# A change to a kernel

A Trainium2 kernel in raw Bass. Each change is traced through the code before it is run; then its result is given, and at the end why.

## The inputs

From the reference program:

~~~python
kernel_name = 'mk_recurrent_d1_jaxref_r8_f6554f'
_drawn_inputs = setup_inputs
def setup_inputs(seed: int=0):
    np.random.seed(seed)
    _w = jnp.asarray
    def _L0_attn_setup():
        import jax, jax.numpy as jnp
        import numpy as np
        B, L, D = (2, 256, 256)
        H, G, E = (16, 4, 128)
        KV = H // G
        OUT = D
        key = jax.random.key(seed)
        ks = jax.random.split(key, 12)
        s_in = 1.0 / np.sqrt(D)
        s_o = 1.0 / np.sqrt(H * E)
        return {'x': jax.random.normal(ks[0], (B, L, D), jnp.float32), 'Wq': jax.random.normal(ks[1], (D, H * E), jnp.float32) * s_in, 'bq': jnp.zeros((H * E,), jnp.float32), 'Wk': jax.random.normal(ks[2], (D, KV * E), jnp.float32) * s_in, 'bk': jnp.zeros((KV * E,), jnp.float32), 'Wv': jax.random.normal(ks[3], (D, KV * E), jnp.float32) * s_in, 'bv': jnp.zeros((KV * E,), jnp.float32), 'Wo': jax.random.normal(ks[4], (H * E, OUT), jnp.float32) * s_o, 'bo': jnp.zeros((OUT,), jnp.float32), 'gamma': jnp.ones((OUT,), jnp.float32), 'beta': jnp.zeros((OUT,), jnp.float32)}
    _L0_attn_in = _L0_attn_setup()
    def _L0_ffn_setup():
        import jax, jax.numpy as jnp
        import numpy as np
        HIDDEN = 256
        INTER = 1024
        BATCH, LOCAL_SEQ = (2, 512)
        key = jax.random.key(seed)
        k1, k2, k3 = jax.random.split(key, 3)
        h_shard = jax.random.normal(k1, (BATCH, LOCAL_SEQ, HIDDEN), dtype=jnp.float32)
        w_gate_up = jax.random.normal(k2, (2 * INTER, HIDDEN), dtype=jnp.float32) * 0.02
        w_down = jax.random.normal(k3, (HIDDEN, INTER), dtype=jnp.float32) * 0.02
        return {'h_shard': h_shard, 'w_gate_up': w_gate_up, 'w_down': w_down}
    _L0_ffn_in = _L0_ffn_setup()
    _d = {'L0_attn_x': _L0_attn_in['x'], 'L0_attn_Wq': _L0_attn_in['Wq'], 'L0_attn_bq': _L0_attn_in['bq'], 'L0_attn_Wk': _L0_attn_in['Wk'], 'L0_attn_bk': _L0_attn_in['bk'], 'L0_attn_Wv': _L0_attn_in['Wv'], 'L0_attn_bv': _L0_attn_in['bv'], 'L0_attn_Wo': _L0_attn_in['Wo'], 'L0_attn_bo': _L0_attn_in['bo'], 'L0_attn_gamma': _L0_attn_in['gamma'], 'L0_attn_beta': _L0_attn_in['beta'], 'L0_ffn_w_gate_up': _L0_ffn_in['w_gate_up'], 'L0_ffn_w_down': _L0_ffn_in['w_down']}
    _x0 = _d['L0_attn_x']
    _d['L0_attn_x'] = jax.random.normal(jax.random.fold_in(jax.random.key(seed), 1), (4, 512, 256), dtype=_x0.dtype)
    del _x0
    return _d
def setup_inputs(seed=0):
    import zlib
    import numpy as np
    out = dict(_drawn_inputs(seed))
    spreads = {'L0_attn_bq': (0.0, 0.8),
     'L0_attn_bk': (0.0, 0.8),
     'L0_attn_bv': (0.0, 0.8),
     'L0_attn_bo': (0.0, 0.8),
     'L0_attn_gamma': (1.0, 0.6),
     'L0_attn_beta': (0.0, 0.8)}
    factors = {'L0_attn_Wq': 8.0,
     'L0_attn_Wk': 8.0,
     'L0_attn_Wv': 8.0,
     'L0_attn_Wo': 8.0,
     'L0_ffn_w_gate_up': 2.798}
    for name, (base, spread) in spreads.items():
        noise = np.random.default_rng([zlib.crc32(name.encode()), seed]).standard_normal(out[name].shape)
        drawn = base * np.exp(spread * noise) if base else spread * noise
        out[name] = jnp.asarray(drawn.astype(out[name].dtype))
    for name, factor in factors.items():
        out[name] = (out[name] * factor).astype(out[name].dtype)
    return out
~~~

## The kernel

This version passes the check below. Parts that the changes do not touch are left out, as marked.

~~~python
import math
from contextlib import ExitStack
import numpy as np
import concourse.bass as bass
from concourse import mybir
F32 = mybir.dt.float32
F32R = mybir.dt.float32r
ALU = mybir.AluOpType
ACT = mybir.ActivationFunctionType
P = 128
B, L, D = 4, 512, 256
H, KV, E = 16, 4, 128
G = H // KV
F = 1024
DC = D // P
FC = F // P
T = L // P
EPS = 1e-5
SCALE = 1.0 / math.sqrt(E)
MASK = -1e9 / SCALE
# ... lines 21 to 27 stand in the diff
t2.0 V o t2.1 Q0 p2.0 W t2.2 Q1 p2.1 Q2 p2.2
t1.0 Q3 o S3.0 t1.1 p1.0 S3.1 p1.1 S3.2
t0.0 S3.3 o S2.0 S2.1 p0.0 S2.2 S2.3
# ... lines 31 to 36 stand in the diff
PAIRS = KV * PAIRS_OF_KV
SCORES_ALL = UNITS * G
def kv_of(u):
    return u // T
def tile_of(u):
    return T - 1 - u % T
def segment(kv, last=False, text=SEGMENT):
    unit = None
    for word in text.split():
        kind, rest = word[0], word[1:]
        if kind in "KVWQS" and last:
            continue
        of = kv + 1 if kind in "KVWQS" else kv
        kind = kind.lower()
        if kind == "q":
            yield kind, of, int(rest)
        elif kind in "kvw":
            yield kind, of
        elif kind == "o":
            if unit:
                yield kind, unit - 1
        else:
            t, i = map(int, rest.split("."))
            u = of * T + T - 1 - t
            if kind == "t":
                unit = u
            yield kind, u, i
    if last:
        yield "o", unit
def proj_index(step):
# ... lines 67 to 91 stand in the diff
        return stack.enter_context(nc.sbuf_tensor(name, shape, dt))
    def pb(name, shape, stack=ctx):
        return stack.enter_context(nc.psum_tensor(name, shape, F32))
    def sem(name):
        return ctx.enter_context(nc.semaphore(name))
    def pair(name, shape, stack=ctx):
        return [sb(f"{name}_{part}", shape, F32R, stack) for part in ("hi", "lo")]
    def f32(ap):
        return ap.bitcast(F32)
    x_v = x.rearrange("b (t p) d -> b p t d", p=P)
    out_v = out.rearrange("b (t p) d -> b p t d", p=P)
    g_v = g_scratch.rearrange("b (t p) d -> b p t d", p=P)
    wq_s = pair("wq", [P, DC, H * E])
    wk_s = pair("wk", [P, DC, KV * E])
    wv_s = pair("wv", [P, DC, KV * E])
    wo_s = pair("wo", [P, H, D])
    xnT = pair("xnT", [P, DC, B * L])
    norm = sb("norm", [P, B * T, 2])
    bias = sb("bias", [P, H + 2 * KV])
# ... lines 111 to 131 stand in the diff
    kT = pair("kT", [P, L])
    vT = sb("vT", [P, L])
    v_s = [pair(f"v{i}", [P, T, E]) for i in range(2)]
    probs = [sb(f"probs{t}", [P, G, (t + 1) * P]) for t in range(T)]
    pT = [pair(f"pT{i}", [P, G * P]) for i in range(2)]
    cT = pair("cT", [P, G * P])
    y = sb("y", [P, T, D])
    least = sb("least", [P, UNITS, G])
    total = sb("total", [P, UNITS, G])
    inv = sb("inv", [P, UNITS, G])
    x_b = sb("x_b", [P, T, D])
    g_b = sb("g_b", [P, T, D])
    xn_b = sb("xn_b", [P, T, D])
    res = sb("res", [P, T, D])
    stats3 = sb("stats3", [P, T, 6])
    mv3 = sb("mv3", [P, T, 2])
    ve3 = sb("ve3", [P, T])
    rstd3 = sb("rstd3", [P, T])
# ... lines 150 to 156 stand in the diff
    proj_ps = [down_ps[:, 0, :], down_ps[:, 1, :]]
# ... lines 158 to 166 stand in the diff
        sem("gate_done"), sem("up_done"), sem("gate_silu"), sem("hid_made"), sem("hid_hi"), sem("hid_split"))
    down_done, g_made, g_stored = sem("down_done"), sem("g_made"), sem("g_stored")
    g_free = sem("g_free")
    proj_done, proj_hi, proj_split = sem("proj_done"), sem("proj_hi"), sem("proj_split")
    scores_done, masked, exp_done, inv_made, probs_made = (
        sem("scores_done"), sem("masked"), sem("exp_done"), sem("inv_made"), sem("probs_made"))
    probsT_done, probsT_hi, probsT_split = sem("probsT_done"), sem("probsT_hi"), sem("probsT_split")
    ctx_done, ctx_hi, ctx_split = sem("ctx_done"), sem("ctx_hi"), sem("ctx_split")
    y_done, y_added = sem("y_done"), sem("y_added")
    x_b_in, g_b_in, xn_b_made, gelu_done, res_made = (
        sem("x_b_in"), sem("g_b_in"), sem("xn_b_made"), sem("gelu_done"), sem("res_made"))
# ... lines 178 to 184 stand in the diff
    wk_v = wk.rearrange("(c p) n -> p c n", p=P)
    wv_v = wv.rearrange("(c p) n -> p c n", p=P)
    wo_v = wo.rearrange("(h p) n -> p h n", p=P)
    half = F // 2
    pieces = []
    def gate_up_cols(w, lo, c):
        return w[:, c, :].rearrange("p (g n) -> p g n", g=2)[:, :, lo:lo + half]
    for lo in (0, half):
# ... lines 193 to 199 stand in the diff
        pieces.append([(wq_v[:, c:c + 1, :], (0, H * E, 1), [w[:, c:c + 1, :] for w in wq_s])])
    for i in range(2):
# ... lines 202 to 209 stand in the diff
    def parts():
        n = 0
        for k, piece in enumerate(pieces):
            for _, at, dst in piece:
                yield n, k, at, dst
                n += 1
    def landed(eng, k):
        eng.wait_ge(raw_in[k % RAW_SLOTS], 16 * len(pieces[k]) + 16 * sum(
            len(pieces[i]) for i in range(k % RAW_SLOTS, k, RAW_SLOTS)))
    block = ctx.enter_context(nc.Block())
    @block.sync
    def _(sp):
        def load_piece(k):
# ... lines 223 to 232 stand in the diff
        load_piece(1)
# ... lines 234 to 247 stand in the diff
            sp.dma_start(g_v[b], g_out[:]).then_inc(g_stored, 16)
            sp.wait_ge(g_stored, 16 * b + 16)
            sp.sem_inc(g_free, 1)
        sp.wait_ge(down_done, B)
# ... lines 252 to 272 stand in the diff
            pool.wait_ge(gelu_done, b + 1)
            pool.wait_ge(xn_b_made, b + 1)
# ... lines 275 to 281 stand in the diff
            for i, (other, op) in enumerate(((over_tiles(gamma_row), ALU.mult), (over_tiles(beta_row), ALU.add),
                                             (g_b[:], ALU.mult))):
                nc.gpsimd.tensor_tensor(res[:], res[:], other, op).then_inc(pool_chain, 1)
                pool.wait_ge(pool_chain, b * 3 + 2 + i)
            nc.gpsimd.tensor_tensor(res[:], res[:], x_b[:], ALU.add).then_inc(out_made, 1)
        def steps(b, order, ends=()):
            done = 0
            for step in order:
                if step[0] == "s":
                    _, u, g = step
                    pool.wait_ge(inv_made, b * SCORES_ALL + u * G + g + 1)
                    p = probs[tile_of(u)][:, g, :]
                    nc.gpsimd.tensor_tensor(p, p, inv[:, u % UNITS, g:g + 1].to_broadcast([P, (tile_of(u) + 1) * P]),
                                            ALU.mult).then_inc(probs_made, 1)
                    done += 1
                for at, work in ends:
                    if step[0] == "s" and done == at:
                        work(b)
        steps(0, segment(-1, text=AHEAD))
        steps(0, segment(0))
        with pool.Fori(0, B - 1) as b:
            for kv in range(1, KV):
                steps(b, segment(kv))
# ... lines 305 to 342 stand in the diff
                    act.wait_ge(proj_done, b * PROJ_ALL + n + 1)
                    if step[0] == "k":
                        nc.scalar.activation(kT[0][:], proj_ps[n % 2], ACT.Identity,
                                             bias=bias[:, H + kv:H + kv + 1]).then_inc(proj_hi, 1)
                    elif step[0] == "q":
                        h = step[2] * KV + kv
                        nc.scalar.activation(qT[step[2]][0][:], proj_ps[n % 2], ACT.Identity,
                                             bias=bias[:, h:h + 1]).then_inc(proj_hi, 1)
                    else:
                        nc.scalar.activation(v_s[kv % 2][0][:].rearrange("p t e -> p (t e)"), proj_ps[n % 2],
                                             ACT.Copy).then_inc(proj_hi, 1)
                elif step[0] == "s":
                    _, u, g = step
                    p = probs[tile_of(u)][:, g, :]
                    act.wait_ge(masked, b * SCORES_ALL + u * G + g + 1)
                    nc.scalar.activation(p, p, ACT.Exp, bias=least[:, u % UNITS, g:g + 1], scale=-1.0,
                                         accum_out=total[:, u % UNITS, g:g + 1]).then_inc(exp_done, 1)
                elif step[0] == "t":
                    r = pair_index(*step[1:])
                    act.wait_ge(probsT_done, b * PAIRS + r + 1)
                    nc.scalar.activation(pT[r % 2][0][:], probsT_ps[r % 2], ACT.Copy).then_inc(probsT_hi, 1)
                elif step[0] == "p" and step[2] == tile_of(step[1]):
                    act.wait_ge(ctx_done, b * UNITS + step[1] + 1)
# ... lines 366 to 428 stand in the diff
                dve.wait_ge(probsT_hi, b * PAIRS + r + 1)
                hi, lo = pT[r % 2]
                nc.vector.tensor_tensor(lo[:], probsT_ps[r % 2], f32(hi[:]), ALU.subtract).then_inc(probsT_split, 1)
            elif step[0] in "kwq":
                n = proj_index(step)
                kv = step[1] % KV
                taken = n - (step[1] + (step[0] != "k")) + 1
                dve.wait_ge(proj_hi, b * (PROJ_ALL - KV) + taken)
                if step[0] == "w":
                    hi, lo = (w[:].rearrange("p t e -> p (t e)") for w in v_s[kv % 2])
                    nc.vector.tensor_tensor(lo, proj_ps[n % 2], f32(hi), ALU.subtract).then_inc(proj_split, 1)
                else:
                    h = H + kv if step[0] == "k" else step[2] * KV + kv
                    hi, lo = kT if step[0] == "k" else qT[step[2]]
                    nc.vector.scalar_tensor_tensor(lo[:], proj_ps[n % 2], bias[:, h:h + 1], f32(hi[:]),
                                                   ALU.add, ALU.subtract).then_inc(proj_split, 1)
            else:
                dve.wait_ge(ctx_hi, b * UNITS + step[1] + 1)
                hi, lo = cT
                nc.vector.tensor_tensor(lo[:], ctx_ps, f32(hi[:]), ALU.subtract).then_inc(ctx_split, 1)
        def xn_again(b):
            dve.wait_ge(x_b_in, 16 * b + 16)
            for t in range(T):
                at = norm[:, bass.ds(b * T + t, 1), :]
                last = nc.vector.tensor_scalar(xn_b[:, t, :], x_b[:, t, :], at[:, 0, 0:1], at[:, 0, 1:2],
                                               ALU.subtract, ALU.mult)
            last.then_inc(xn_b_made, 1)
        def statistics(b):
            dve.wait_ge(res_made, b + 1)
            for t in range(T):
                last = nc.vector.bn_stats(stats3[:, t, :], res[:, t, :])
            last.then_inc(stats3_done, 1)
            dve.wait_ge(stats3_done, b + 1)
            nc.vector.memset(ve3[:], EPS)
            for t in range(T):
                last = nc.vector.bn_aggr(mv3[:, t, :], stats3[:, t, :])
            last.then_inc(aggr3_done, 1)
            dve.wait_ge(aggr3_done, b + 1)
            nc.vector.tensor_tensor(ve3[:], mv3[:, :, 1], ve3[:], ALU.add).then_inc(var3_made, 1)
        def norm_again(b):
            dve.wait_ge(rstd3_made, b + 1)
            for t in range(T):
# ... lines 471 to 476 stand in the diff
                    _, u, g = step
                    t = tile_of(u)
                    n = u * G + g
                    dve.wait_ge(scores_done, b * SCORES_ALL + n + 1)
                    nc.vector.memset(total[:, u % UNITS, g:g + 1], 0.0)
                    nc.vector.tensor_tensor_reduce(
                        out=probs[t][:, g, :], in0=scores_ps[n % 2][:, 0:(t + 1) * P],
                        in1=mask[:, (T - 1 - t) * P:], scale=-SCALE, scalar=BIG, op0=ALU.add, op1=ALU.min,
                        accum_out=least[:, u % UNITS, g:g + 1]).then_inc(masked, 1)
                elif step[0] == "inv":
                    _, u, g = step
                    dve.wait_ge(exp_done, b * SCORES_ALL + u * G + g + 1)
                    nc.vector.reciprocal(inv[:, u % UNITS, g:g + 1], total[:, u % UNITS, g:g + 1]).then_inc(inv_made, 1)
                elif step[0] == "low":
                    low_part(step[1], b)
                elif step[0] == "v":
# ... lines 493 to 495 left out
                    nc.vector.tensor_scalar(vT[:], proj_ps[n % 2], bias[:, h:h + 1], None,
                                            ALU.add).then_inc(proj_split, 1)
                else:
                    u = step[1]
                    t = tile_of(u)
                    dve.wait_ge(y_done, b * UNITS + u + 1)
                    base = bo_row if kv_of(u) % KV == 0 else y[:, t, :]
                    nc.vector.tensor_tensor(y[:, t, :], y_ps, base, ALU.add).then_inc(y_added, 1)
                for at, work in ends:
                    if step == at:
                        work(b)
        def low_of(kv, *step):
            return "low", (step[0], kv, *step[1:])
        steps(0, segment(-1, text=AHEAD))
        steps(0, segment(0))
        with dve.Fori(0, B - 1) as b:
# ... lines 512 to 521 stand in the diff
            for i, (a, c) in enumerate(PASSES):
# ... lines 523 to 564 stand in the diff
            if n >= 2:
                pe.wait_ge(proj_split, b * PROJ_ALL + n - 1)
            if kind == "w":
                pe.wait_ge(proj_split, b * PROJ_ALL + proj_index(("v", kv)) + 1)
                for j in range(T):
                    last = nc.tensor.transpose(proj_ps[n % 2][:, j * P:(j + 1) * P], vT[:, j * P:(j + 1) * P], ident[:])
            else:
                w_s = {"k": wk_s, "v": wv_s, "q": wq_s}[kind]
                at = (step[2] * KV + kv % KV if kind == "q" else kv % KV) * E
                row = b + kv // KV
                for c in range(DC):
                    last = product(proj_ps[n % 2], [w[:, c, at:at + E] for w in w_s],
                                   [w[:, c, bass.ds(row * L, L)] for w in xnT], c == 0, c == DC - 1)
            last.then_inc(proj_done, 1)
# ... lines 579 to 587 left out
        def transposes(b, u, j):
# ... lines 589 to 593 left out
            for g in range(G):
                last = nc.tensor.transpose(probsT_ps[r % 2][:, g * P:(g + 1) * P],
                                           probs[tile_of(u)][:, g, j * P:(j + 1) * P], ident[:])
            last.then_inc(probsT_done, 1)
        def values(b, u, j):
            r = pair_index(u, j)
            pe.wait_ge(probsT_split, b * PAIRS + r + 1)
            if j == 0:
                pe.wait_ge(proj_split, b * PROJ_ALL + proj_index(("w", kv_of(u))) + 1)
                if u:
                    pe.wait_ge(ctx_split, b * UNITS + u)
            last = product(ctx_ps, [w[:, j, :] for w in v_s[kv_of(u) % 2]], [w[:] for w in pT[r % 2]],
                           j == 0, j == tile_of(u))
            if j == tile_of(u):
                last.then_inc(ctx_done, 1)
        def output(b, u):
            pe.wait_ge(ctx_split, b * UNITS + u + 1)
            if u:
                pe.wait_ge(y_added, b * UNITS + u)
            for g in range(G):
                last = product(y_ps, [w[:, g * P:(g + 1) * P] for w in cT], [w[:, g * KV + kv_of(u) % KV, :] for w in wo_s],
# ... lines 615 to 620 stand in the diff
                if step[0] in "kvwq":
                    project(b, step)
                elif step[0] == "s":
                    scores(b, *step[1:])
                elif step[0] == "t":
                    transposes(b, *step[1:])
                elif step[0] == "p":
                    values(b, *step[1:])
                else:
                    output(b, step[1])
# ... lines 631 to 636 left out
        for kv in range(1, KV):
# ... lines 638 to 670 left out
~~~

## The check

Each version is built for the chip and then run in the instruction-level simulator with its race detector on. The run must end, and the outputs must be finite and agree with the reference within bounds. A version can fail by a data race, a semaphore race, a deadlock, NaN or inf, wrong values, a read of memory that it has not written, or a refusal by the build. The simulator fills memory that was never written with NaN and refuses most reads of bytes that still belong to an earlier tile.

## Change 1, to the kernel above

~~~diff
--- before.py
+++ after.py
@@ -21,7 +21,8 @@
 BIG = 3.0e38
 PASSES = ((0, 1), (1, 0), (0, 0))
 PIECE = 2048
-INVERSE_LAG = 2
+EXP_LAG = (2, 2, 2, 2)
+INVERSE_LAG = (3, 3, 3, 3)
 RAW_SLOTS = 2
 SEGMENT = """
 t3.0 s1.0 o t3.1 s1.1 p3.0 s1.2 t3.2 s1.3 p3.1 s0.0 s0.1 t3.3 s0.2 p3.2 s0.3 K p3.3
@@ -31,6 +32,7 @@
 """
 AHEAD = "K V Q0 W Q1 Q2 Q3 S3.0 S3.1 S3.2 S3.3 S2.0 S2.1 S2.2 S2.3"
 UNITS = KV * T
+LAST = (KV - 1) * T
 PROJ_OF_KV = 3 + G
 PROJ_ALL = KV * PROJ_OF_KV
 PAIRS_OF_KV = T * (T + 1) // 2
@@ -67,25 +69,30 @@
     return step[1] * PROJ_OF_KV + ["k", "v", "q0", "w", "q1", "q2", "q3"].index(step[0] + "".join(map(str, step[2:])))
 def pair_index(u, j):
     return kv_of(u) * PAIRS_OF_KV + sum(tile + 1 for tile in range(tile_of(u) + 1, T)) + j
+def behind(steps, lag, i):
+    for j, x in enumerate(steps[:i]):
+        if x[0] == "s":
+            turn = min(j + lag[tile_of(x[1])], len(steps))
+            if turn == i:
+                yield x
+def scalar_steps(steps):
+    steps = list(steps)
+    for i in range(len(steps) + 1):
+        yield from behind(steps, EXP_LAG, i)
+        if i < len(steps) and steps[i][0] != "s":
+            yield steps[i]
 def vector_steps(steps):
     steps = list(steps)
-    order = []
-    for i, step in enumerate(steps):
-        before = [x for x in steps[max(0, i - INVERSE_LAG):i + 1] if x[0] == "s"]
+    for i in range(len(steps) + 1):
+        step = steps[i] if i < len(steps) else ("end",)
         if step[0] == "s":
-            order.append(("masked", *step[1:]))
-        takes_low = [x for x in steps[max(0, i - 1):i] if x[0] in "kwqt" or x[0] == "p" and x[2] == tile_of(x[1])]
-        order += [("low", x) for x in takes_low]
-        if i >= INVERSE_LAG and steps[i - INVERSE_LAG][0] == "s":
-            order.append(("inv", *steps[i - INVERSE_LAG][1:]))
-        if step[0] in "vo":
-            order.append(step)
-        assert step[0] != "t" or ("s", step[1], G - 1) not in before
-    tail = steps[-INVERSE_LAG:]
-    if tail[-1][0] in "kwqt" or tail[-1][0] == "p":
-        order.append(("low", tail[-1]))
-    order += [("inv", *x[1:]) for x in tail if x[0] == "s"]
-    return order
+            yield "masked", *step[1:]
+        before = steps[i - 1] if i else ("start",)
+        if before[0] in ("k", "w", "q", "t") or before[0] == "p" and before[2] == tile_of(before[1]):
+            yield "low", before
+        yield from (("inv", *x[1:]) for x in behind(steps, INVERSE_LAG, i))
+        if step[0] in ("v", "o"):
+            yield step
 def build(nc, x, wq, wk, wv, wo, wgu, wd, bqkv, rows, ident_in, mask_in, g_scratch, out):
     ctx = ExitStack()
     def sb(name, shape, dt=F32, stack=ctx):
@@ -111,21 +118,22 @@
     rowc = sb("rowc", [P, 3, D])
     ident = sb("ident", [P, P])
     mask = sb("mask", [P, L])
-    neghalf = sb("neghalf", [P, B * T])
+    neghalf = sb("neghalf", [P, T])
+    warm = sb("warm", [P, 1])
     bo_row, gamma_row, beta_row = (rowc[:, i, :] for i in range(3))
     early = ExitStack()
     wgu_s = pair("wgu", [P, DC, 2 * F], early)
     wd_s = pair("wd", [P, FC, D], early)
     raw = [sb(f"raw{i}", [P, PIECE], F32, early) for i in range(RAW_SLOTS)]
     first = ExitStack()
-    x_all = sb("x_all", [P, B, T, D], F32, first)
     xn = sb("xn", [P, 2, T, D], F32, first)
+    x_row = [sb(f"x_row{b}", [P, T, D], F32, first) for b in range(B)]
     stats1 = sb("stats1", [P, B * T, 6], F32, first)
     ve1 = sb("ve1", [P, B * T], F32, first)
     first.close()
+    hidT = [pair(f"hidT{i}", [P, L], early) for i in range(2)]
     gate = sb("gate", [P, 2, L], F32, early)
     hid = sb("hid", [P, 2, L], F32, early)
-    hidT = [pair(f"hidT{i}", [P, L], early) for i in range(2)]
     g_out = sb("g_out", [P, T, D], F32, early)
     early.close()
     qT = [pair(f"qT{g}", [P, L]) for g in range(G)]
@@ -150,7 +158,8 @@
     bank = [pb(f"bank{i}", [P, 4, P]) for i in range(4)]
     down_ps = pb("down_ps", [P, T, L])
     flat = [b[:].rearrange("p a n -> p (a n)") for b in bank]
-    xT_ps = [flat[0:2], flat[2:4]]
+    xT_ps = [flat[0:2], flat[2:4],
+             [down_ps[:, 0, :], down_ps[:, 1, :]], [down_ps[:, 2, :], down_ps[:, 3, :]]]
     gate_ps, up_ps = flat[0:2], flat[2:4]
     scores_ps = flat[0:2]
     probsT_ps = flat[2:4]
@@ -158,9 +167,10 @@
     ctx_ps = down_ps[:, 2, :]
     y_ps = down_ps[:, 3, 0:D]
     x_in = [sem(f"x_in{b}") for b in range(B)]
-    const_in = sem("const_in")
+    ident_loaded, const_in = sem("ident_loaded"), sem("const_in")
     raw_in = [sem(f"raw_in{i}") for i in range(RAW_SLOTS)]
-    ffn_hi, ffn_split, attn_hi, attn_split = sem("ffn_hi"), sem("ffn_split"), sem("attn_hi"), sem("attn_split")
+    ffn_hi, ffn_split_dve, ffn_split_pool = sem("ffn_hi"), sem("ffn_split_dve"), sem("ffn_split_pool")
+    attn_hi, attn_split = sem("attn_hi"), sem("attn_split")
     stats_done, aggr_done, var_made, rstd_made = sem("stats_done"), sem("aggr_done"), sem("var_made"), sem("rstd_made")
     xn_made, xT_done, xT_hi, xT_split = sem("xn_made"), sem("xT_done"), sem("xT_hi"), sem("xT_split")
     gate_done, up_done, gate_silu, hid_made, hid_hi, hid_split = (
@@ -178,7 +188,10 @@
     stats3_done, aggr3_done, var3_made, rstd3_made, z_made, out_made, out_stored, pool_chain = (
         sem("stats3_done"), sem("aggr3_done"), sem("var3_made"), sem("rstd3_made"), sem("z_made"),
         sem("out_made"), sem("out_stored"), sem("pool_chain"))
-    consts_set = sem("consts_set")
+    table_warm = sem("table_warm")
+    tile_gelu, tile_var, tile_root, tile_normed, tile_chain_pool, tile_chain_dve, tile_out_pool, tile_out_dve, tile_scaled = (
+        sem("tile_gelu"), sem("tile_var"), sem("tile_root"), sem("tile_normed"), sem("tile_chain_pool"),
+        sem("tile_chain_dve"), sem("tile_out_pool"), sem("tile_out_dve"), sem("tile_scaled"))
     wgu_v = wgu.rearrange("(c p) (g n) -> p c g n", p=P, g=2)
     wd_v = wd.rearrange("(c p) n -> p c n", p=P)
     wq_v = wq.rearrange("(c p) n -> p c n", p=P)
@@ -193,7 +206,8 @@
         pieces.append([(wgu_v[:, c, :, lo:lo + half], (c * 2 * half, 2 * half, 2),
                         [gate_up_cols(w, lo, c) for w in wgu_s]) for c in range(DC)])
         if lo == 0:
-            pieces.append([(wd_v, (0, FC * D, FC), [w[:, :, :] for w in wd_s])])
+            pieces.append([(wd_v[:, i:i + FC // 2, :], (i * D, FC // 2 * D, FC // 2),
+                            [w[:, i:i + FC // 2, :] for w in wd_s]) for i in (0, FC // 2)])
     pieces.append([(wk_v, (0, DC * KV * E, DC), [w[:, :, :] for w in wk_s]),
                    (wv_v, (DC * KV * E, DC * KV * E, DC), [w[:, :, :] for w in wv_s])])
     for c in range(DC):
@@ -202,8 +216,11 @@
         hs = slice(i * H // 2, (i + 1) * H // 2)
         pieces.append([(wo_v[:, hs, :], (0, H // 2 * D, H // 2), [w[:, hs, :] for w in wo_s])])
     FFN_PIECES = 3
+    DVE_PARTS = (0, 4, 5)
+    POOL_PARTS = (1, 2, 3)
     FFN_PARTS = sum(len(p) for p in pieces[:FFN_PIECES])
     ALL_PARTS = sum(len(p) for p in pieces)
+    POOL_TILE = 2
     def raw_view(k, at):
         start, width, n = at
         return raw[k % RAW_SLOTS][:, start:start + width].rearrange("p (a n) -> p a n", a=n)
@@ -223,10 +240,10 @@
             for src, at, _ in pieces[k]:
                 sp.dma_start(raw_view(k, at), src).then_inc(raw_in[k % RAW_SLOTS], 16)
         def load_tokens(b):
-            sp.dma_start(x_all[:, b], x_v[b]).then_inc(x_in[b], 16)
+            sp.dma_start(x_row[b][:], x_v[b]).then_inc(x_in[b], 16)
         load_tokens(0)
         load_tokens(1)
-        sp.dma_start(ident[:], ident_in).then_inc(const_in, 16)
+        sp.dma_start(ident[:], ident_in).then_inc(ident_loaded, 16)
         load_piece(0)
         load_tokens(2)
         load_tokens(3)
@@ -234,14 +251,9 @@
         sp.dma_start(mask[:], mask_in).then_inc(const_in, 16)
         sp.dma_start(bias[:], bqkv).then_inc(const_in, 16)
         sp.dma_start(rowc[:], rows).then_inc(const_in, 16)
-        done_parts = 0
-        for k in range(RAW_SLOTS, len(pieces)):
-            done_parts += len(pieces[k - RAW_SLOTS])
-            if k - RAW_SLOTS < FFN_PIECES:
-                sp.wait_ge(ffn_split, done_parts)
-            else:
-                sp.wait_ge(attn_split, done_parts - FFN_PARTS)
-            load_piece(k)
+        sp.wait_ge(ffn_split_dve, 1)
+        sp.wait_ge(ffn_split_pool, 1)
+        load_piece(2)
         sp.sem_inc(g_free, 1)
         for b in range(B):
             sp.wait_ge(g_made, b + 1)
@@ -252,21 +264,55 @@
         for b in range(B):
             sp.dma_start(x_b[:], x_v[b]).then_inc(x_b_in, 16)
             sp.dma_start(g_b[:], g_v[b]).then_inc(g_b_in, 16)
-            sp.wait_ge(out_made, b + 1)
-            sp.dma_start(out_v[b], res[:]).then_inc(out_stored, 16)
-            sp.wait_ge(out_stored, 16 * b + 16)
+            if b < B - 1:
+                sp.wait_ge(out_made, b + 1)
+                sp.dma_start(out_v[b], res[:]).then_inc(out_stored, 16)
+                sp.wait_ge(out_stored, 16 * b + 16)
+        for i, t in enumerate(reversed(range(T))):
+            if t == POOL_TILE:
+                sp.wait_ge(tile_out_pool, 1)
+            else:
+                sp.wait_ge(tile_out_dve, i + 1 - (t < POOL_TILE))
+            sp.dma_start(out_v[B - 1][:, t, :], res[:, t, :]).then_inc(out_stored, 16)
+        sp.wait_ge(out_stored, 16 * (B - 1 + T))
     @block.gpsimd
     def _(pool):
         nc.gpsimd.memset(neghalf[:], -0.5).then_inc(pool_chain, 1)
         pool.wait_ge(pool_chain, 1)
-        pool.wait_ge(var_made, 1)
-        nc.gpsimd.tensor_tensor(norm[:, :, 1], ve1[:], neghalf[:], ALU.pow).then_inc(rstd_made, 1)
+        def root1(b):
+            pool.wait_ge(var_made, b + 1)
+            nc.gpsimd.tensor_tensor(norm[:, b * T:(b + 1) * T, 1], ve1[:, b * T:(b + 1) * T], neghalf[:],
+                                    ALU.pow).then_inc(rstd_made, 1)
+        def ffn_low(part):
+            for n, k, at, (hi, lo) in parts():
+                if n == part:
+                    pool.wait_ge(ffn_hi, n + 1)
+                    nc.gpsimd.tensor_tensor(lo, raw_view(k, at), f32(hi), ALU.subtract).then_inc(ffn_split_pool, 1)
+        root1(0)
+        root1(1)
+        ffn_low(POOL_PARTS[0])
+        root1(2)
+        root1(3)
+        for part in POOL_PARTS[1:]:
+            ffn_low(part)
+        def load_piece(k):
+            for src, at, _ in pieces[k]:
+                pool.dma_start(raw_view(k, at), src).then_inc(raw_in[k % RAW_SLOTS], 16)
+        load_piece(FFN_PIECES)
+        pool.wait_ge(ffn_split_dve, len(DVE_PARTS))
+        load_piece(FFN_PIECES + 1)
+        done_parts = FFN_PARTS
         for n, k, at, (hi, lo) in parts():
             if k >= FFN_PIECES:
                 landed(pool, k)
                 nc.gpsimd.tensor_copy(hi, raw_view(k, at)).then_inc(attn_hi, 1)
                 pool.wait_ge(attn_hi, n - FFN_PARTS + 1)
                 nc.gpsimd.tensor_tensor(lo, raw_view(k, at), f32(hi), ALU.subtract).then_inc(attn_split, 1)
+                if n + 1 == done_parts + len(pieces[k]):
+                    done_parts = n + 1
+                    if k + RAW_SLOTS < len(pieces):
+                        pool.wait_ge(attn_split, done_parts - FFN_PARTS)
+                        load_piece(k + RAW_SLOTS)
         def over_tiles(row):
             return row.rearrange("p (a n) -> p a n", a=1).to_broadcast([P, T, D])
         def residual(b):
@@ -275,7 +321,7 @@
             nc.gpsimd.tensor_tensor(res[:], res[:], xn_b[:], ALU.add).then_inc(res_made, 1)
         def root(b):
             pool.wait_ge(var3_made, b + 1)
-            nc.gpsimd.tensor_tensor(rstd3[:], ve3[:], neghalf[:, 0:T], ALU.pow).then_inc(rstd3_made, 1)
+            nc.gpsimd.tensor_tensor(rstd3[:], ve3[:], neghalf[:], ALU.pow).then_inc(rstd3_made, 1)
         def output(b):
             pool.wait_ge(z_made, b + 1)
             pool.wait_ge(g_b_in, 16 * b + 16)
@@ -305,38 +351,72 @@
             steps(b, segment(KV), ((G, residual), (2 * G, root), (2 * G, output)))
         for kv in range(1, KV):
             steps(B - 1, segment(kv, last=kv == KV - 1))
-        for work in (residual, root, output):
-            work(B - 1)
+        for i, t in enumerate(reversed(range(T))):
+            if t == 0:
+                at = (slice(None), POOL_TILE)
+                pool.wait_ge(tile_normed, 1)
+                pool.wait_ge(g_b_in, 16 * B)
+                for n, (other, op) in enumerate(((gamma_row, ALU.mult), (beta_row, ALU.add), (g_b[at], ALU.mult))):
+                    nc.gpsimd.tensor_tensor(res[at], res[at], other, op).then_inc(tile_chain_pool, 1)
+                    pool.wait_ge(tile_chain_pool, n + 1)
+                nc.gpsimd.tensor_tensor(res[at], res[at], x_b[at], ALU.add).then_inc(tile_out_pool, 1)
+            pool.wait_ge(tile_var, i + 1)
+            nc.gpsimd.tensor_tensor(rstd3[:, t:t + 1], ve3[:, t:t + 1], neghalf[:, 0:1], ALU.pow).then_inc(tile_root, 1)
     @block.scalar
     def _(act):
-        def weight_hi(piece):
+        def ffn_high(*which):
             for n, k, at, (hi, lo) in parts():
-                if k == piece:
+                if n in which:
                     landed(act, k)
                     nc.scalar.activation(hi, raw_view(k, at), ACT.Copy).then_inc(ffn_hi, 1)
-        for b in range(B):
+        def xT_high(b):
             for c in range(DC):
                 act.wait_ge(xT_done, b * DC + c + 1)
-                nc.scalar.activation(xnT[0][:, c, b * L:(b + 1) * L], xT_ps[b % 2][c], ACT.Copy).then_inc(xT_hi, 1)
-            if b == 1:
-                weight_hi(0)
-        weight_hi(1)
-        weight_hi(2)
-        with act.Fori(0, B) as b:
-            for c in range(FC):
-                act.wait_ge(gate_done, b * FC + c + 1)
-                nc.scalar.activation(gate[:, c % 2], gate_ps[c % 2], ACT.Silu).then_inc(gate_silu, 1)
-                act.wait_ge(hid_made, b * FC + c + 1)
-                nc.scalar.activation(hidT[c % 2][0][:], hid[:, c % 2], ACT.Copy).then_inc(hid_hi, 1)
+                nc.scalar.activation(xnT[0][:, c, b * L:(b + 1) * L], xT_ps[b][c], ACT.Copy).then_inc(xT_hi, 1)
+        def gate_part(b, c):
+            act.wait_ge(gate_done, b * FC + c + 1)
+            nc.scalar.activation(gate[:, c % 2], gate_ps[c % 2], ACT.Silu).then_inc(gate_silu, 1)
+        def hid_high(b, c):
+            act.wait_ge(hid_made, b * FC + c + 1)
+            nc.scalar.activation(hidT[c % 2][0][:], hid[:, c % 2], ACT.Copy).then_inc(hid_hi, 1)
+        def silu_out(b):
             act.wait_ge(g_free, b + 1)
             act.wait_ge(down_done, b + 1)
             nc.scalar.activation(g_out[:], down_ps[:, :, 0:D], ACT.Silu).then_inc(g_made, 1)
+        act.wait_ge(table_warm, 1)
+        nc.scalar.activation(warm[:], warm[:], ACT.Silu).then_inc(table_warm, 1)
+        ffn_high(0, 1)
+        xT_high(0)
+        xT_high(1)
+        gate_part(0, 0)
+        ffn_high(2, 3)
+        xT_high(2)
+        xT_high(3)
+        hid_high(0, 0)
+        for c in range(1, FC):
+            gate_part(0, c)
+            hid_high(0, c)
+            if c == 1:
+                ffn_high(4, 5)
+        with act.Fori(1, B) as b:
+            gate_part(b, 0)
+            silu_out(b - 1)
+            for c in range(FC):
+                if c:
+                    gate_part(b, c)
+                hid_high(b, c)
+        silu_out(B - 1)
         def gelu(b):
             act.wait_ge(x_b_in, 16 * b + 16)
             act.wait_ge(y_added, b * UNITS + UNITS)
             nc.scalar.activation(res[:], y[:], ACT.Gelu).then_inc(gelu_done, 1)
-        def steps(b, order, gelu_behind=None):
-            for step in order:
+        def tile_gelu_of(u):
+            act.wait_ge(x_b_in, 16 * B)
+            act.wait_ge(y_added, (B - 1) * UNITS + u + 1)
+            t = tile_of(u)
+            nc.scalar.activation(res[:, t, :], y[:, t, :], ACT.Gelu).then_inc(tile_gelu, 1)
+        def steps(b, order, gelu_behind=None, tiles_behind=None):
+            for step in scalar_steps(order):
                 if step[0] in "kwq":
                     n = proj_index(step)
                     kv = step[1] % KV
@@ -366,63 +446,84 @@
                     nc.scalar.activation(cT[0][:], ctx_ps, ACT.Copy).then_inc(ctx_hi, 1)
                 if step == gelu_behind:
                     gelu(b)
+                if tiles_behind and step in tiles_behind:
+                    tile_gelu_of(tiles_behind[step])
         steps(0, segment(-1, text=AHEAD))
         steps(0, segment(0))
         with act.Fori(0, B - 1) as b:
             for kv in range(1, KV):
                 steps(b, segment(kv))
             steps(b, segment(KV), gelu_behind=("t", KV * T, 1))
-        for kv in range(1, KV):
-            steps(B - 1, segment(kv, last=kv == KV - 1))
-        gelu(B - 1)
+        for kv in range(1, KV - 1):
+            steps(B - 1, segment(kv))
+        steps(B - 1, segment(KV - 1, last=True), tiles_behind={
+            ("t", LAST + 2, 0): LAST, ("p", LAST + 2, 1): LAST + 1, ("t", LAST + 3, 0): LAST + 2})
+        tile_gelu_of(LAST + 3)
     @block.vector
     def _(dve):
-        for b in range(B):
+        nc.vector.memset(warm[:], 0.0).then_inc(table_warm, 1)
+        def mean_and_variance(b):
             dve.wait_ge(x_in[b], 16)
             for t in range(T):
-                last = nc.vector.bn_stats(stats1[:, b * T + t, :], x_all[:, b, t, :])
-        last.then_inc(stats_done, 1)
-        dve.wait_ge(stats_done, 1)
-        for t in range(B * T):
-            last = nc.vector.bn_aggr(norm[:, t, :], stats1[:, t, :])
-        last.then_inc(aggr_done, 1)
-        dve.wait_ge(aggr_done, 1)
-        nc.vector.tensor_scalar(ve1[:], norm[:, :, 1], EPS, None, ALU.add).then_inc(var_made, 1)
-        dve.wait_ge(rstd_made, 1)
+                last = nc.vector.bn_stats(stats1[:, b * T + t, :], x_row[b][:, t, :])
+            last.then_inc(stats_done, 1)
+            dve.wait_ge(stats_done, b + 1)
+            for t in range(b * T, (b + 1) * T):
+                last = nc.vector.bn_aggr(norm[:, t, :], stats1[:, t, :])
+            last.then_inc(aggr_done, 1)
+            dve.wait_ge(aggr_done, b + 1)
+            nc.vector.tensor_scalar(ve1[:, b * T:(b + 1) * T], norm[:, b * T:(b + 1) * T, 1], EPS, None,
+                                    ALU.add).then_inc(var_made, 1)
         def normalise(b):
+            dve.wait_ge(rstd_made, b + 1)
+            if b >= 2:
+                dve.wait_ge(xT_done, (b - 1) * DC)
             for t in range(T):
-                last = nc.vector.tensor_scalar(xn[:, b % 2, t, :], x_all[:, b, t, :], norm[:, b * T + t, 0:1],
+                last = nc.vector.tensor_scalar(xn[:, b % 2, t, :], x_row[b][:, t, :], norm[:, b * T + t, 0:1],
                                                norm[:, b * T + t, 1:2], ALU.subtract, ALU.mult)
             last.then_inc(xn_made, 1)
         def xT_low(b):
             for c in range(DC):
                 dve.wait_ge(xT_hi, b * DC + c + 1)
                 part = [w[:, c, b * L:(b + 1) * L] for w in xnT]
-                nc.vector.tensor_tensor(part[1], xT_ps[b % 2][c], f32(part[0]), ALU.subtract).then_inc(xT_split, 1)
-        def weight_low(piece):
+                nc.vector.tensor_tensor(part[1], xT_ps[b][c], f32(part[0]), ALU.subtract).then_inc(xT_split, 1)
+        def ffn_low(*which):
             for n, k, at, (hi, lo) in parts():
-                if k == piece:
+                if n in which:
                     dve.wait_ge(ffn_hi, n + 1)
-                    nc.vector.tensor_tensor(lo, raw_view(k, at), f32(hi), ALU.subtract).then_inc(ffn_split, 1)
+                    nc.vector.tensor_tensor(lo, raw_view(k, at), f32(hi), ALU.subtract).then_inc(ffn_split_dve, 1)
+        def hid_part(b, c):
+            dve.wait_ge(up_done, b * FC + c + 1)
+            dve.wait_ge(gate_silu, b * FC + c + 1)
+            nc.vector.tensor_tensor(hid[:, c % 2], gate[:, c % 2], up_ps[c % 2], ALU.mult).then_inc(hid_made, 1)
+        def hid_low(b, c):
+            dve.wait_ge(hid_hi, b * FC + c + 1)
+            nc.vector.tensor_tensor(hidT[c % 2][1][:], hid[:, c % 2], f32(hidT[c % 2][0][:]),
+                                    ALU.subtract).then_inc(hid_split, 1)
+        mean_and_variance(0)
+        mean_and_variance(1)
         normalise(0)
         normalise(1)
         xT_low(0)
+        ffn_low(DVE_PARTS[0])
+        xT_low(1)
+        mean_and_variance(2)
+        mean_and_variance(3)
         normalise(2)
-        xT_low(1)
         normalise(3)
-        weight_low(0)
+        hid_part(0, 0)
         xT_low(2)
         xT_low(3)
-        weight_low(1)
-        weight_low(2)
-        with dve.Fori(0, B) as b:
+        hid_low(0, 0)
+        for c in range(1, FC):
+            hid_part(0, c)
+            hid_low(0, c)
+            if c == 1:
+                ffn_low(*DVE_PARTS[1:])
+        with dve.Fori(1, B) as b:
             for c in range(FC):
-                dve.wait_ge(up_done, b * FC + c + 1)
-                dve.wait_ge(gate_silu, b * FC + c + 1)
-                nc.vector.tensor_tensor(hid[:, c % 2], gate[:, c % 2], up_ps[c % 2], ALU.mult).then_inc(hid_made, 1)
-                dve.wait_ge(hid_hi, b * FC + c + 1)
-                nc.vector.tensor_tensor(hidT[c % 2][1][:], hid[:, c % 2], f32(hidT[c % 2][0][:]),
-                                        ALU.subtract).then_inc(hid_split, 1)
+                hid_part(b, c)
+                hid_low(b, c)
         def low_part(step, b):
             if step[0] == "t":
                 r = pair_index(*step[1:])
@@ -471,6 +572,33 @@
                 last = nc.vector.tensor_scalar(res[:, t, :], res[:, t, :], mv3[:, t, 0:1], rstd3[:, t:t + 1],
                                                ALU.subtract, ALU.mult)
             last.then_inc(z_made, 1)
+        def tile_statistics(u):
+            i, t = u - LAST, tile_of(u)
+            dve.wait_ge(tile_gelu, i + 1)
+            nc.vector.tensor_tensor(res[:, t, :], res[:, t, :], xn_b[:, t, :], ALU.add).then_inc(tile_chain_dve, 1)
+            dve.wait_ge(tile_chain_dve, i * 3 + 1)
+            nc.vector.bn_stats(stats3[:, t, :], res[:, t, :]).then_inc(tile_chain_dve, 1)
+            dve.wait_ge(tile_chain_dve, i * 3 + 2)
+            nc.vector.bn_aggr(mv3[:, t, :], stats3[:, t, :]).then_inc(tile_chain_dve, 1)
+            dve.wait_ge(tile_chain_dve, i * 3 + 3)
+            nc.vector.tensor_scalar(ve3[:, t:t + 1], mv3[:, t, 1:2], EPS, None, ALU.add).then_inc(tile_var, 1)
+        def tile_output(u):
+            i, t = u - LAST, tile_of(u)
+            r = res[:, t, :]
+            dve.wait_ge(tile_root, i + 1)
+            if t == POOL_TILE:
+                nc.vector.tensor_scalar(r, r, mv3[:, t, 0:1], rstd3[:, t:t + 1],
+                                        ALU.subtract, ALU.mult).then_inc(tile_normed, 1)
+                return
+            done = 3 * (i - (t < POOL_TILE))
+            dve.wait_ge(g_b_in, 16 * B)
+            nc.vector.scalar_tensor_tensor(r, r, mv3[:, t, 0:1], gamma_row, ALU.subtract, ALU.mult).then_inc(tile_scaled, 1)
+            dve.wait_ge(tile_scaled, done + 1)
+            nc.vector.scalar_tensor_tensor(r, r, rstd3[:, t:t + 1], beta_row, ALU.mult, ALU.add).then_inc(tile_scaled, 1)
+            dve.wait_ge(tile_scaled, done + 2)
+            nc.vector.tensor_tensor(r, r, g_b[:, t, :], ALU.mult).then_inc(tile_scaled, 1)
+            dve.wait_ge(tile_scaled, done + 3)
+            nc.vector.tensor_tensor(r, r, x_b[:, t, :], ALU.add).then_inc(tile_out_dve, 1)
         def steps(b, order, ends=()):
             for step in vector_steps(order):
                 if step[0] == "masked":
@@ -512,10 +640,19 @@
             for kv in range(1, KV):
                 steps(b, segment(kv), ((low_of(kv + 1, "k"), xn_again),) if kv == KV - 1 else ())
             steps(b, segment(KV), ((low_of(KV + 1, "q", 0), statistics), (low_of(KV + 1, "q", 2), norm_again)))
-        for kv in range(1, KV):
-            steps(B - 1, segment(kv, last=kv == KV - 1), ((("masked", (KV - 1) * T + T - 1, 0), xn_again),) if kv == KV - 1 else ())
-        statistics(B - 1)
-        norm_again(B - 1)
+        for kv in range(1, KV - 1):
+            steps(B - 1, segment(kv))
+        again = (("masked", LAST + T - 1, 0), xn_again)
+        steps(B - 1, segment(KV - 1, last=True), (
+            again,
+            (("o", LAST + 1), lambda b: tile_statistics(LAST)),
+            (("low", ("p", LAST + 2, 1)), lambda b: tile_statistics(LAST + 1)),
+            (("low", ("p", LAST + 2, 1)), lambda b: tile_output(LAST)),
+            (("o", LAST + 2), lambda b: tile_output(LAST + 1)),
+            (("o", LAST + 2), lambda b: tile_statistics(LAST + 2)),
+            (("low", ("p", LAST + 3, 0)), lambda b: tile_output(LAST + 2))))
+        tile_statistics(LAST + 3)
+        tile_output(LAST + 3)
     @block.tensor
     def _(pe):
         def product(dst, left, right, first, last):
@@ -523,42 +660,56 @@
                 ins = nc.tensor.matmul(dst, left[a], right[c], start=first and i == 0,
                                        stop=last and i == len(PASSES) - 1)
             return ins
-        pe.wait_ge(const_in, 64)
-        for b in range(B):
+        def transpose_tokens(b):
             pe.wait_ge(xn_made, b + 1)
-            if b >= 2:
-                pe.wait_ge(xT_split, (b - 1) * DC)
             for c in range(DC):
                 for t in range(T):
-                    last = nc.tensor.transpose(xT_ps[b % 2][c][:, t * P:(t + 1) * P],
+                    last = nc.tensor.transpose(xT_ps[b][c][:, t * P:(t + 1) * P],
                                                xn[:, b % 2, t, c * P:(c + 1) * P], ident[:])
                 last.then_inc(xT_done, 1)
-        def gate_up(b, c):
+        def gate_up(b, c, first=False):
             if c >= 2:
                 pe.wait_ge(hid_made, b * FC + c - 1)
-            if c in (0, FC // 2):
-                pe.wait_ge(ffn_split, len(pieces[0]) if c == 0 else FFN_PARTS)
+            if first and c in (0, FC // 2):
+                pe.wait_ge(ffn_split_dve, 1 if c == 0 else len(DVE_PARTS))
+                pe.wait_ge(ffn_split_pool, 1)
             for i, (ps, done) in enumerate(((gate_ps, gate_done), (up_ps, up_done))):
                 at = i * F + c * P
                 for k in range(DC):
                     last = product(ps[c % 2], [w[:, k, at:at + P] for w in wgu_s],
                                    [w[:, k, bass.ds(b * L, L)] for w in xnT], k == 0, k == DC - 1)
                 last.then_inc(done, 1)
-        def down(b, c):
-            if c == 0:
-                pe.wait_ge(ffn_split, len(pieces[0]) + len(pieces[1]))
+        def down(b, c, first=False):
+            if first and c in (0, FC // 2):
+                pe.wait_ge(ffn_split_pool, 2 if c == 0 else len(POOL_PARTS))
             pe.wait_ge(hid_split, b * FC + c + 1)
             for t in range(T):
                 last = product(down_ps[:, t, 0:D], [w[:, t * P:(t + 1) * P] for w in hidT[c % 2]],
                                [w[:, c, :] for w in wd_s], c == 0, c == FC - 1)
             return last
-        pe.wait_ge(xT_split, B * DC)
-        with pe.Fori(0, B) as b:
-            for c in range(FC):
-                gate_up(b, c)
-                if c:
-                    down(b, c - 1)
+        def ffn_row(b, first=False, last=False):
+            for c in range(1, FC):
+                gate_up(b, c, first)
+                if first and c == 1:
+                    transpose_tokens(2)
+                    transpose_tokens(3)
+                    pe.wait_ge(xT_split, B * DC)
+                down(b, c - 1, first)
+            if not last:
+                gate_next(b + 1)
             down(b, FC - 1).then_inc(down_done, 1)
+        def gate_next(b):
+            pe.wait_ge(hid_made, b * FC - 1)
+            gate_up(b, 0)
+        pe.wait_ge(ident_loaded, 16)
+        transpose_tokens(0)
+        transpose_tokens(1)
+        pe.wait_ge(xT_split, 2 * DC)
+        gate_up(0, 0, first=True)
+        ffn_row(0, first=True)
+        with pe.Fori(1, B - 1) as b:
+            ffn_row(b)
+        ffn_row(B - 1, last=True)
         def project(b, step):
             kind, kv = step[0], step[1]
             n = proj_index(step)
@@ -615,6 +766,7 @@
                                g == 0, g == G - 1)
             last.then_inc(y_done, 1)
         pe.wait_ge(attn_split, ALL_PARTS - FFN_PARTS)
+        pe.wait_ge(const_in, 48)
         pe.wait_ge(g_made, B)
         def steps(b, order):
             for step in order:
~~~

### Trace

1. The diff in order.
   - Lag constants, `LAST`, and `behind`/`scalar_steps`/`vector_steps`: the order of exp, low and inv steps.
   - `neghalf` becomes [P,T]. `warm` is new. `x_all` becomes four `x_row`, with `xn` placed first. `hidT` moves ahead of `gate`.
   - `xT_ps` gains four banks of `down_ps`.
   - Semaphores: `ident_loaded`, `ffn_split_dve`, `ffn_split_pool`, `table_warm`, `tile_*`.
   - `wd` is cut into two parts.
   - SP: fewer piece loads, and a per-tile output for the last row.
   - Pool: `root1`, `ffn_low`, the loads of pieces 3 onward, and the tile roots.
   - ACT, DVE and PE: the early phase is interleaved, the FFN rows are pipelined, and the last attention row ends tile by tile.

2. Arena. Relative to the `first` region, `xn` covers 0..8192 and the rows start at 8192, 12288, 16384 and 20480. The overlay puts `hidT` at 0..8192, `gate` at 8192..12288, `hid` at 12288..16384 and `g_out` at 16384..20480. Does `gate` hit live row 0? `gate_part(0,0)` needs `gate_done`, and PE first does `pe.wait_ge(xT_split, 2 * DC)`, which follows `normalise(0)` and `normalise(1)`. `hid` replaces row 1 after the same point. `hid_high(0,0)` comes after `xT_high(3)`, which needs `xT_done` 8, so every read of `xn` is over. These overlays close.

3. PSUM. Tokens 2 and 3 are transposed into `down_ps`. `down(0,0)` follows `pe.wait_ge(xT_split, B * DC)`, that is 8, and DVE's low reads come after ACT's. `gate_up(0,0)` overwrites banks 0 and 2 only after `xT_split` 4. `normalise(2)` waits for `xT_done` 2 and `normalise(3)` for 4, so the halves of `xn` are free.

4. FFN rows. Could `down(1,0)` overwrite row 0's sums before `silu_out(0)` reads them? It waits for `hid_split` 9, which needs `hid_high(1,0)`. ACT issues that after `silu_out(0)`, and the Trainium skill page on PSUM calls ACT's queue strict FIFO. `gate_next(1)` waits for `hid_made` 7, which frees bank 0. `gate_up(1,1)` follows `down(0,7)`, which waited for `hid_split` 8. Middle row 2 waits for 15 at c=0. The last row has no `gate_next`. `hidT[0]` is rewritten after `down_done`. No cycle appears: `gate_part(b,0)` precedes `silu_out(b-1)`, and `gate_next` precedes the final `down`.

5. Early order. ACT takes parts 0,1, then 2,3, then 4,5, so `ffn_hi` reaches n+1 exactly. DVE has parts 0,4,5 and Pool has 1,2,3. PE waits for dve 1 and pool 1 at c=0, dve 3 at c=4, and pool 2 and 3 for the two halves of `wd`. Pool's `root1(2)` waits behind part 1 only, which ACT makes before any token copy. No deadlock.

6. Raw slots. Piece 2 goes to slot 0 after `ffn_split_dve` 1 and `ffn_split_pool` 1, which are parts 0 and 1. Piece 4 goes to slot 0 after `pool.wait_ge(ffn_split_dve, len(DVE_PARTS))`, 3, which are parts 4 and 5. Piece 3 goes to slot 1, whose last readers are parts 2 and 3. Who orders these reads before the load?

7. The lines are `for part in POOL_PARTS[1:]: ffn_low(part)` and then at once `load_piece(FFN_PIECES)`. `ffn_low(3)` waits for `ffn_hi` 4, issues a Pool `tensor_tensor` reading `raw_view(1, at)` (elements 1024..2047 of `raw[1]`), and increments `ffn_split_pool` to 3. Pool never waits for `ffn_split_pool`. The next instruction is a `pool.dma_start` that writes `raw[1]` from element 0 (wk), and another writes 1024..2047 (wv).

8. Does the Pool queue order them by itself? The Trainium skill page on the GPSIMD engine says that consecutive Pool instructions are no barrier between the Q7 cores, and that completion gates only what waits on the semaphore. The DMA moves the bytes apart from the engine. The removed SP code held this edge: `sp.wait_ge(ffn_split, done_parts)` before piece 3, with `done_parts` covering piece 1. The new attention loop has it too, `pool.wait_ge(attn_split, done_parts - FFN_PARTS)` before its load. At piece 3 nothing replaces it. `ffn_hi` 4 covers ACT's reads only. The write and the low-part read are unordered.

9. Counts on `raw_in`. Slot 1 stands at 32 after piece 1, and piece 3 brings it to 64, which matches `landed`. Piece 1's landing was observed through `ffn_hi`, so the semaphore itself has no mixed wait. In the attention loop, piece 3 ends at n=7, waits for 2 and loads piece 5; piece 4 then follows in the same way.

10. Attention lags. Exp runs at i=j+2, inv at i=j+3, and both lists flush at `len(steps)`. Inv at i needs exp from ACT's i-1, which needs masked from i-3. Low at i-1 needs ACT's i-1, whose exp needs masked i-3. In the last segment `t2.2 p2.1 p2.2` gives low of t2.2 at p2.1, without waiting for p2.2. No cycle.

11. Last row. `("o", LAST + 1)` follows t1.0, and ACT's gelu of `LAST` stands behind t1.0 with `y_added` already given. The next tile follows the same pattern at p1.1, and the gelu behind t0.0 waits for the `y_added` of the `o` step after it. `tile_scaled` bases are 0, 3 and 6, `tile_chain_dve` 0, 3, 6 and 9. SP waits for dve 1, pool 1, dve 2 and dve 3, and the final `out_stored` is 16*7=112 for 3+4 stores. `x_b_in` 16*B implies that row 2's `res` was stored. `const_in` 48 matches three loads; `warm` is set before its read. These close.

12. Weighing. Values, counts and progress hold everywhere traced. The open place is Pool's load of piece 3 over `raw[1]` while its own subtracts of parts 2 and 3 may still read it, with no completion wait between. The remaining doubt is whether the detector takes a Pool DMA as ordered behind Pool compute. The forecast is a data race in `raw[1]`.

Verdict before the run: it fails with a data race (chance of passing: 27 in 100).

### Result

The version failed with a data race.

~~~text
RaceCondition: Single-core race (core 0)
WRITE(raw1) without proper synchronization with prior op READ(raw1) which is Pool instruction #12, but this WRITE is only synchronized with Pool instructions through #9. The current op is SDMA packets on SWDGE queue 0 (qPoolDynamic) engines 0,1,2,3,4,5,6,7,8,9,10,11,12,13,14,15 (#0 on engine 0).
Prior Instruction I-127 :  PL TensorTensor wait:S[ffn_hi]>=3 out=[dt.float32r@wd_lo_set:[[2048, 128], [1, 1024]]] in=[dt.float32@raw1_set:[[2048, 128], [1, 1024]], dt.float32@wd_hi_set:[[2048, 128], [1, 1024]]] op=AluOpType.subtract  update:S[ffn_split_pool]++1
Current Instruction I-130 :  PL DMACopy out=[dt.float32@raw1_set:[[2048, 128], [512, 2], [1, 512]]] in=[dt.float32@in_wk_set:[[512, 128], [65536, 2], [1, 512]]] queue=qPoolDynamic mode=Copy oob_is_err=True cce_op=AluOpType.bypass single_packet=False ant_dge_precooked=False  update:S[raw_in1]+=16
~~~

## Trying a fix

Steps 7 and 8 found it. `I-127` is Pool's subtract of part 2 (`ffn_hi` 3) reading `raw1`; `I-130` is the `wk` load of piece 3 overwriting it. The load needs a wait for `ffn_split_pool` 3, which covers parts 2 and 3.

~~~diff
--- before.py
+++ after.py
@@ -299,4 +299,5 @@
             for src, at, _ in pieces[k]:
                 pool.dma_start(raw_view(k, at), src).then_inc(raw_in[k % RAW_SLOTS], 16)
+        pool.wait_ge(ffn_split_pool, len(POOL_PARTS))
         load_piece(FFN_PIECES)
         pool.wait_ge(ffn_split_dve, len(DVE_PARTS))
~~~

The wait reaches 3 only when all Pool subtracts are complete, and `ffn_hi` 3 and 4 already cover ACT's reads of `raw1`. Both loads of piece 3 then follow every reader. The three increments come from earlier Pool instructions, so no cycle arises. Piece 4 waits for DVE's parts, and later loads wait for `attn_split`. The remaining risk is a fault hidden in the interleaved FFN rows or the tile-by-tile ending, which the first run never reached. Chance of passing: 83 in 100.

The patched version stopped with an error in the simulator.

~~~text
RuntimeError: Attempt to update semaphore #107 raw_in1 in software dma but it must start at 0 and instead its value is 32
~~~

### A second try, on top of the first

The race is no longer reported: the wait closed it, and a second fault it hid now shows. SP's two DMAs of piece 1 leave `raw_in1` at 32. Change 1 moved pieces 3 to 7 to `pool.dma_start`, yet its `load_piece` still increments `raw_in[k % RAW_SLOTS]`. The message wants a software DMA's semaphore to start at 0; the Trainium skill page on DMA asks for a dedicated one, at 0 on first use. Piece 4 repeats the slip on `raw_in[0]`, already used by pieces 0 and 2, as do pieces 5 to 7 on both. Each Pool piece therefore needs a semaphore that SP never touches, with `landed` counting only that piece's increments. One per piece also keeps any later Pool load from starting on an earlier piece's count, while the loads stay on Pool as intended.

~~~diff
--- before.py
+++ after.py
@@ -217,4 +217,5 @@
         pieces.append([(wo_v[:, hs, :], (0, H // 2 * D, H // 2), [w[:, hs, :] for w in wo_s])])
     FFN_PIECES = 3
+    pool_raw_in = [sem(f"pool_raw_in{k}") for k in range(FFN_PIECES, len(pieces))]
     DVE_PARTS = (0, 4, 5)
     POOL_PARTS = (1, 2, 3)
@@ -232,4 +233,7 @@
                 n += 1
     def landed(eng, k):
+        if k >= FFN_PIECES:
+            eng.wait_ge(pool_raw_in[k - FFN_PIECES], 16 * len(pieces[k]))
+            return
         eng.wait_ge(raw_in[k % RAW_SLOTS], 16 * len(pieces[k]) + 16 * sum(
             len(pieces[i]) for i in range(k % RAW_SLOTS, k, RAW_SLOTS)))
@@ -298,5 +302,5 @@
         def load_piece(k):
             for src, at, _ in pieces[k]:
-                pool.dma_start(raw_view(k, at), src).then_inc(raw_in[k % RAW_SLOTS], 16)
+                pool.dma_start(raw_view(k, at), src).then_inc(pool_raw_in[k - FFN_PIECES], 16)
         pool.wait_ge(ffn_split_pool, len(POOL_PARTS))
         load_piece(FFN_PIECES)
~~~

Five new semaphores start at 0 and serve Pool DMAs only. Piece 3 brings its own to 32 with two parts; pieces 4 to 7 bring theirs to 16, and `landed` waits for exactly those totals. `raw_in` still counts pieces 0 to 2 for ACT. Slot reuse keeps its `attn_split` waits. The five extra semaphores should fit the 256 on the core, of which some are reserved. What remains is a fault in the FFN rows or the last row, not yet reached. Chance of passing: 84 in 100.

The patched version passed the check.

The run confirms that the added wait and Pool's own semaphores together pass the check; the patched version was not run on a chip. The patch cures both faults and keeps the change. It gives up only the overlap of the `wk` load with Pool's subtract of part 3, for which a wait at 2 would suffice. Two semaphores, one per slot, look sufficient by the rule of 0 at first use; no run tested the semaphore hunks without the wait.

## Why change 1 failed

The Trainium skill's GPSIMD page gives the deciding rule: a Pool instruction's completion gates what waits on its semaphore, and does not hold back the next Pool instruction. Before the change, `sp.wait_ge(ffn_split, done_parts)` protected the reload.

The second fault's rule is in the message and the skill's DMA page: a software DMA's semaphore must be 0 at first use. SP formerly issued every load on `raw_in`.

What the race does on a chip is not run.

The trace in hindsight. Steps 7 and 8 decided the race: Pool's own subtracts, no wait on `ffn_split_pool`, then the load over `raw[1]`. The first result settles step 12's doubt: the detector does not take a Pool DMA as ordered behind Pool compute. Step 9's counts recompute (32, then 64), but the step did not ask whether Pool's DMAs may start on a semaphore that SP's had raised. The race hid that second fault until the first try. The trace did not name it, and step 12 was wrong to leave the race as its only open place.

To carry over. When a buffer reload moves from another queue onto the engine whose compute last read the buffer, check that a wait or an explicit drain on the engine covers that compute's completion before its DMA. A wait on the input's producer, here `ffn_hi`, does not cover the engine's own reads. Check also that a DMA moved onto Pool raises a semaphore that the other queue's DMAs have not raised, still at 0 at Pool's first use of it. Several Pool DMAs may share it, as the two of piece 3 do.
